# A change to a kernel

A Trainium2 kernel in raw Bass. Each change is traced through the code before it is run; then its result is given, and at the end why.

## The inputs

From the reference program:

~~~python
kernel_name = 'mk_decoder_preln_d2_seqx_r4_35be61'
~~~

The reference program's inputs, by name, type and shape:

~~~text
x: float32 [32, 128, 256]
ctx_1024: float32 [32, 128, 256]
mask_BxS2_bf1: bool [32, 128]
L0_attn_w_attn: float32 [768, 256]
L0_attn_b_attn: float32 [768]
L0_attn_w_proj: float32 [256, 256]
L0_attn_b_proj: float32 [256]
L0_attn_w_assign: float32 [64, 256]
L0_xattn_Wq: float32 [256, 256]
L0_xattn_bq: float32 [256]
L0_xattn_Wk: float32 [256, 256]
L0_xattn_bk: float32 [256]
L0_xattn_Wv: float32 [256, 256]
L0_xattn_bv: float32 [256]
L0_xattn_Wo: float32 [256, 256]
L0_xattn_bo: float32 [256]
L0_ffn_w_gate: float32 [1024, 256]
L0_ffn_w_up: float32 [1024, 256]
L0_ffn_w_down: float32 [256, 1024]
L1_attn_wq: float32 [256, 16, 16]
L1_attn_wk: float32 [256, 16, 16]
L1_attn_wv: float32 [256, 16, 16]
L1_attn_wo: float32 [256, 256]
L1_attn_omega: float32 [64, 16]
L1_attn_ln1_g: float32 [256]
L1_attn_ln1_b: float32 [256]
L1_attn_w1: float32 [256, 1024]
L1_attn_b1: float32 [1024]
L1_attn_w2: float32 [1024, 256]
L1_attn_b2: float32 [256]
L1_attn_ln2_g: float32 [256]
L1_attn_ln2_b: float32 [256]
L1_xattn_w_q: float32 [256, 256]
L1_xattn_w_k: float32 [256, 256]
L1_xattn_w_v: float32 [256, 256]
L1_xattn_w_o: float32 [256, 256]
L1_ffn_w1: float32 [8, 1024, 256]
L1_ffn_w2: float32 [8, 256, 512]
L1_ffn_router_w: float32 [8, 256]
~~~

## The kernel

This version passes the check below. Parts that the changes do not touch are left out, as marked.

~~~python
from contextlib import ExitStack
import numpy as np
import concourse.bass as bass
import concourse.mybir as mybir
F32 = mybir.dt.float32
BF16 = mybir.dt.bfloat16
U8 = mybir.dt.uint8
I32 = mybir.dt.int32
ALU = mybir.AluOpType
ACT = mybir.ActivationFunctionType
AX = mybir.AxisListType
P = 128
B, S, D = 32, 128, 256
CH = D // P
H, HD = 16, 16
HH = H // CH
VW = HD + 1
G = 4
GROUPS = B // G
UH = 4
UNITS = G * H // UH
NC = 32
GS = 64
KS = S + NC
KL = GS + NC
EPS = 1e-5
EPS_IN = 1e-6
ROUND = 1.5 * 2.0**23
MASK_FILL = -1e8
INNER = 1024
IC = INNER // P
# ... lines 32 to 37 stand in the diff
        self.sem = nc.alloc_semaphore(name)
        self.per_turn = per_turn
        if per_turn and start is None:
            nc.gpsimd.sem_inc(self.sem, per_turn)
    def at(self, r, k):
        return r * self.per_turn + k
class Ring:
    def __init__(self, ctx, nc, name, banks, jobs, skipped=None):
        self.banks = [ctx.enter_context(nc.psum_tensor(f"{name}_bank{b}", [P, 512], F32)) for b in range(banks)]
        self._filled = [nc.alloc_semaphore(f"{name}_filled{b}") for b in range(banks)]
        self._drained = [nc.alloc_semaphore(f"{name}_drained{b}") for b in range(banks)]
        self.place = {job: (i % banks, i // banks) for i, job in enumerate(jobs)}
        self.uses = [len(jobs[b::banks]) for b in range(banks)]
        skipped = len(jobs) if skipped is None else skipped
        for b in range(banks):
            for sem in (self._filled[b], self._drained[b]):
                nc.gpsimd.sem_inc(sem, len(range(b, skipped, banks)))
# ... lines 55 to 66 left out
def bc(ap, shape):
    return ap.to_broadcast(shape)
class Stream:
    def __init__(self, ctx, nc):
        def sb(n, s):
            return ctx.enter_context(nc.sbuf_tensor(n, s, F32))
        self.x = sb("stream", [P, B * D])
        self.mean = [sb(f"mean{i}", [P, B]) for i in range(2)]
        self.rstd = [sb(f"rstd{i}", [P, B]) for i in range(2)]
# ... lines 76 to 79 left out
def seq(r, t, width=D):
    return bass.ds(r * (G * width) + (t - G) * width, width)
def group(r, width):
    return bass.ds(r * (G * width) - G * width, G * width)
class Rows:
    def __init__(self, ctx, nc, name, dest, mean, rstd, eps):
        def sb(n, s):
            return ctx.enter_context(nc.sbuf_tensor(f"{name}_{n}", s, F32))
        self.dest, self.mean, self.rstd, self.eps = dest, mean, rstd, eps
        self.slot = sb("rows", [P, 2, D])
# ... lines 90 to 125 left out
class Region:
# ... lines 127 to 132 left out
    def take(self, *shape, dt=F32):
        per_word = 4 // np.dtype(mybir.dt.np(dt)).itemsize
        words = -(-int(np.prod(shape)) // per_word)
        assert self.taken + words <= self.raw.shape[1]
        flat = self.raw[:, self.taken:self.taken + words]
        self.taken += words
        if dt != F32:
            flat = flat.bitcast(dt)
        if len(shape) == 2:
            return flat.rearrange("p (a b) -> p a b", a=shape[0])
        return flat
class AttentionWeights:
    def __init__(self, nc, region, name, kind):
        self.name, self.kind = name, kind
# ... lines 147 to 160 left out
        self.loaded = Tally(nc, f"{name}_weights_loaded", 0)
        self.total = 16 * (4 + (4 if self.biased else 0) + (5 if self.own else 1) + (1 if kind == "masked" else 0))
# ... lines 163 to 185 left out
        self.loaded = Tally(nc, "bit_weights_loaded", 0)
# ... lines 187 to 191 left out
class PerformerWeights:
# ... lines 193 to 196 left out
        self.loaded = Tally(nc, "perf_weights_loaded", 0)
    def fetch(self, eng, io):
        for tile, key in ((self.wq, "wq"), (self.wk, "wk"), (self.wv, "wv"), (self.wo, "wo")):
            eng.dma_start(tile[:, :, :], io[f"perf_{key}"].rearrange("(c p) o -> p c o", p=P)).then_inc(self.loaded.sem, 16)
        eng.dma_start(self.omega[:, :], io["omega"]).then_inc(self.loaded.sem, 16)
        eng.dma_start(self.half_heads[:, :], io["half_heads"]).then_inc(self.loaded.sem, 16)
class MlpWeights:
    def __init__(self, nc, region):
        self.w1, self.w2, self.b1 = region.take(CH, INNER), region.take(IC, D), region.take(IC)
        self.g1, self.c1, self.g2, self.c2, self.b2 = (region.take(D) for _ in range(5))
        self.loaded = Tally(nc, "mlp_weights_loaded", 0)
    def fetch(self, eng, io):
        eng.dma_start(self.w1[:, :, :], io["mlp_w1"].rearrange("(c p) o -> p c o", p=P)).then_inc(self.loaded.sem, 16)
        eng.dma_start(self.w2[:, :, :], io["mlp_w2"].rearrange("(c p) o -> p c o", p=P)).then_inc(self.loaded.sem, 16)
        eng.dma_start(self.b1[:, :], io["mlp_b1"]).then_inc(self.loaded.sem, 16)
        for tile, key in ((self.g1, "ln1_g"), (self.c1, "ln1_b"), (self.g2, "ln2_g"), (self.c2, "ln2_b"), (self.b2, "b2")):
            eng.dma_start(tile[:, :], io[f"mlp_{key}"].partition_broadcast(P)).then_inc(self.loaded.sem, 16)
class RouterTables:
    def __init__(self, nc, region):
        self.router = region.take(CH, E)
# ... lines 217 to 228 stand in the diff
def load_phase(nc, st, io, ident, following):
    with ExitStack() as ctx:
        x_loaded = Tally(nc, "ld_x_loaded", 0)
        const_loaded = Tally(nc, "ld_const_loaded", 0)
        stats_ready = Tally(nc, "ld_stats_ready", 0)
        half_ready = Tally(nc, "ld_half_ready", 0)
        aggr_ready = Tally(nc, "ld_aggr_ready", 0)
        var_ready = Tally(nc, "ld_var_ready", 0)
        raw = ctx.enter_context(nc.sbuf_tensor("ld_raw", [P, B, 6], F32))
        mv = ctx.enter_context(nc.sbuf_tensor("ld_mv", [P, B, 2], F32))
        var = ctx.enter_context(nc.sbuf_tensor("ld_var", [P, B], F32))
        mhalf = ctx.enter_context(nc.sbuf_tensor("ld_mhalf", [P, B], F32))
        block = ctx.enter_context(nc.Block())
        @block.sync
        def _(sp):
            for q in range(4):
                n = B // 4
                sp.dma_start(st.x[:, q * n * D:(q + 1) * n * D].rearrange("p (n d) -> p n d", n=n),
                             io["x"].rearrange("(n p) d -> p n d", p=P)[:, q * n:(q + 1) * n, :]).then_inc(x_loaded.sem, 16)
            sp.dma_start(ident[:, :], io["ident"]).then_inc(const_loaded.sem, 16)
            sp.wait_ge(const_loaded.sem, 16)
        @block.scalar
        def _(act):
            following.fetch(act, io)
        @block.vector
        def _(dve):
            dve.wait_ge(x_loaded.sem, 64)
            for b in range(B):
                dve.bn_stats(raw[:, b, :], st.x[:, b * D:(b + 1) * D]).then_inc(stats_ready.sem, 1)
            dve.wait_ge(stats_ready.sem, B)
            for b in range(B):
                dve.bn_aggr(mv[:, b, :], raw[:, b, :]).then_inc(aggr_ready.sem, 1)
        @block.gpsimd
        def _(pool):
            pool.memset(mhalf[:, :], -0.5).then_inc(half_ready.sem, 1)
            pool.wait_ge(aggr_ready.sem, B)
            pool.tensor_copy(st.mean[0][:, :], mv[:, :, 0])
            pool.tensor_scalar(var[:, :], mv[:, :, 1], EPS, None, ALU.add).then_inc(var_ready.sem, 1)
            pool.wait_ge(var_ready.sem, 1)
            pool.wait_ge(half_ready.sem, 1)
            pool.tensor_tensor(st.rstd[0][:, :], var[:, :], mhalf[:, :], ALU.pow).then_inc(var_ready.sem, 1)
def attention_phase(nc, st, io, ident, name, kind, weights, following):
# ... lines 271 to 276 left out
    mean, rstd = st.mean[st.now], st.rstd[st.now]
# ... lines 278 to 286 left out
    with ExitStack() as ctx:
        def sb(n, s, dt=F32):
            return ctx.enter_context(nc.sbuf_tensor(f"{name}_{n}", s, dt))
        def tally(n, per, start=None):
            return Tally(nc, f"{name}_{n}", per, start)
        wq, wk, wv, wo, spread = weights.wq, weights.wk, weights.wv, weights.wo, weights.spread
        loaded, all_loaded = weights.loaded, weights.total
        if biased:
            bq, bk, bv, bo = weights.bq, weights.bk, weights.bv, weights.bo
        if own:
# ... lines 297 to 300 left out
            pair = sb("pair", [P, G * GS // 2])
# ... lines 302 to 311 left out
        xn = sb("xn", [P, G, D])
        xT = sb("xT", [P, CH, G, KC])
# ... lines 314 to 326 left out
        xn_ready = tally("xn_ready", G, 0)
# ... lines 328 to 338 left out
        rows = Rows(ctx, nc, name, st.x, mean_next, rstd_next, EPS)
# ... lines 340 to 343 left out
        block = ctx.enter_context(nc.Block())
        @block.sync
        def _(sp):
            if own:
                following.fetch(sp, io)
            else:
                context = io["ctx"].rearrange("(n p) d -> p n d", p=P)
                sp.dma_start(cin[:, :, :], context[:, 0:G, :]).then_inc(ctx_loaded.sem, 16)
                if kind == "masked":
                    sp.dma_start(mrow[:, :], io["mask"][1, :].partition_broadcast(P)).then_inc(ctx_loaded.sem, 16)
                following.fetch(sp, io)
                with sp.Fori(1, GROUPS, 1) as r:
                    sp.wait_ge(wide.filled(("cT", CH - 1)), wide.full(r - 1, ("cT", CH - 1)))
                    sp.dma_start(cin[:, :, :], context[:, bass.ds(r * G, G), :]).then_inc(ctx_loaded.sem, 16)
                    if kind == "masked":
                        sp.wait_ge(mask_ready.sem, mask_ready.at(r - 1, 1))
                        sp.dma_start(mrow[:, :].rearrange("p (a k) -> p a k", a=1),
                                     io["mask"][bass.ds(r + 1, 1), :].partition_broadcast(P)).then_inc(ctx_loaded.sem, 16)
# ... lines 362 to 404 left out
        def _(pe):
# ... lines 406 to 425 left out
            def prepare(r, part):
# ... lines 427 to 453 left out
                if own and part in (4, 5):
                    for t in range((part - 4) * 2, (part - 4) * 2 + 2):
                        pe.wait_ge(wide.drained(("v", t)), wide.free(r, ("v", t)))
                        for rows, at, n in ((0, 0, GS), (0, GS, GS), (GS, S, NC)):
                            col = D if at == GS else 0
# ... lines 459 to 470 left out
            def attend(r, more):
# ... lines 472 to 502 left out
                def values(u):
# ... lines 504 to 508 left out
                    for h in range(UH):
                        col = (g * UH + h) * VW
# ... lines 511 to 597 left out
        def _(dve):
# ... lines 599 to 606 left out
            def prepare_self(r, part):
                pairs = [P, G * GS // 2, 2]
                logits = wide.bank("logits")[:, 0:G * GS].rearrange("p (n k) -> p n k", k=2)
                e2, w2 = (a[:, :, :].rearrange("p t (n k) -> p (t n) k", k=2) for a in (expo, wts))
# ... lines 611 to 627 left out
                    dve.tensor_reduce(pair[:, :], e2, AX.X, ALU.add).then_inc(wide.drained("logits"), 1)
# ... lines 629 to 714 left out
def bitlinear_phase(nc, st, io, weights, following):
    mean, rstd = st.mean[st.now], st.rstd[st.now]
# ... lines 717 to 719 left out
    with ExitStack() as ctx:
        def sb(n, s, dt=F32):
            return ctx.enter_context(nc.sbuf_tensor(f"bit_{n}", s, dt))
        def tally(n, per, start=None):
# ... lines 724 to 726 left out
        rawf, identb, loaded = weights.raw, weights.identb, weights.loaded
# ... lines 728 to 730 left out
        xn = sb("xn", [P, G, D])
# ... lines 732 to 755 left out
        rows = Rows(ctx, nc, "bit", st.x, st.mean[st.now ^ 1], st.rstd[st.now ^ 1], EPS)
# ... lines 757 to 760 left out
        block = ctx.enter_context(nc.Block())
        @block.sync
        def _(sp):
            following.fetch(sp, io)
        @block.gpsimd
        def _(pool):
            rows.pool_start(pool)
            pool.memset(ones[:, :], 1.0).then_inc(ones_ready.sem, 1)
            pool.wait_ge(wstep.sem, 1)
            with pool.Fori(1, GROUPS + 1, 1) as r:
                for s in range(1, STEPS):
                    if s - 1 < G - 1:
                        t = s - 1
                        pool.wait_ge(hr_ready.sem, hr_ready.at(r, t + 1))
                        before = (r, ("hT", t - 2)) if t >= 2 else (r - 1, ("hT", t + 2))
                        pool.wait_ge(turned.filled(before[1]), turned.full(*before))
                        pool.tensor_tensor(hq[:, t % 2, :], h[:, t % 2, :], bc(round_col[:, :], [P, INNER]),
                                           ALU.subtract).then_inc(hq_ready.sem, 1)
                    if 0 <= s - 4 < G:
                        rows.store(pool, r, s - 4)
                rows.store_stats(pool, r)
        @block.tensor
        def _(pe):
# ... lines 784 to 788 left out
            def prepare(r):
# ... lines 790 to 792 left out
                for t in range(G):
                    for c in range(CH):
                        col = c * G * S + t * S
# ... lines 796 to 908 left out
                dve.tensor_scalar(xqT[:, :, :].rearrange("p c k -> p (c k)"), turned.bank("xT")[:, :].bitcast(BF16),
                                  127.0, -128.0, ALU.min, ALU.max).then_inc(turned.drained("xT"), 1)
# ... lines 911 to 974 left out
def performer_phase(nc, st, io, ident, y, weights, following):
    mean, rstd = st.mean[st.now], st.rstd[st.now]
# ... lines 977 to 983 left out
    with ExitStack() as ctx:
        def sb(n, s, dt=F32):
            return ctx.enter_context(nc.sbuf_tensor(f"perf_{n}", s, dt))
        def tally(n, per, start=None):
            return Tally(nc, f"perf_{n}", per, start)
        wq, wk, wv, wo, loaded = weights.wq, weights.wk, weights.wv, weights.wo, weights.loaded
        omega, half_heads = weights.omega, weights.half_heads
        floor = sb("floor", [P, 1])
        xn = sb("xn", [P, G, D])
        kept = sb("kept", [P, G, D])
        xT = sb("xT", [P, CH, G * S])
# ... lines 995 to 1006 left out
        xn_ready = tally("xn_ready", G, 0)
# ... lines 1008 to 1015 left out
        rows = Rows(ctx, nc, "perf", y, st.mean_in, st.rstd_in, EPS_IN)
# ... lines 1017 to 1020 left out
        block = ctx.enter_context(nc.Block())
        @block.sync
        def _(sp):
            following.fetch(sp, io)
        @block.gpsimd
        def _(pool):
            rows.pool_start(pool)
            pool.memset(v[:, :, :, HD:VW], 1.0).then_inc(const_ready.sem, 1)
            pool.memset(kv[:, :, :, :], 0.0).then_inc(const_ready.sem, 1)
            pool.memset(floor[:, :], 1e-6 * NF ** 0.5).then_inc(const_ready.sem, 1)
            pool.wait_ge(const_ready.sem, 3)
            with pool.Fori(1, GROUPS + 1, 1) as r:
                for s in range(STEPS):
                    if s < UNITS:
                        pool.wait_ge(ex_ready.sem, ex_ready.at(r, s + 1))
                        flat = f[:, s % FS, :, :].rearrange("p h m -> p (h m)")
                        pool.tensor_tensor(flat, flat, bc(floor[:, :], [P, HH * NF]), ALU.add).then_inc(f_ready.sem, 1)
                    if s >= 12 and (s - 12) % 4 == 0 and (s - 12) // 4 < G:
                        t = (s - 12) // 4
                        rows.store(pool, r, t)
                rows.store_stats(pool, r)
        @block.tensor
        def _(pe):
# ... lines 1044 to 1051 left out
            def prepare(r, part):
# ... lines 1053 to 1075 left out
                if part == 4:
                    pe.wait_ge(square_ready.sem, square_ready.at(r, 2 * CH))
                    pe.wait_ge(wide.drained("squares"), wide.free(r, "squares"))
                    for t in range(G):
                        for w in range(2):
                            for c in range(CH):
                                col = (t * 2 + w) * H + c * HH
# ... lines 1083 to 1085 left out
            def attend(r, more):
# ... lines 1087 to 1094 left out
                def use(u):
# ... lines 1096 to 1103 left out
                    for j in range(4):
                        pair = c * 4 + j
# ... lines 1106 to 1113 left out
                def combine(u):
# ... lines 1115 to 1120 left out
                    for j in range(4):
                        pair = c * 4 + j
# ... lines 1123 to 1272 left out
def mlp_phase(nc, st, io, ident, y, weights, following):
    wide = [("hT", k) for k in range(IC)] + [("xT", c) for c in range(CH)]
    with ExitStack() as ctx:
        def sb(n, s, dt=F32):
            return ctx.enter_context(nc.sbuf_tensor(f"mlp_{n}", s, dt))
        def tally(n, per, start=None):
            return Tally(nc, f"mlp_{n}", per, start)
        w1, w2, b1, loaded = weights.w1, weights.w2, weights.b1, weights.loaded
# ... lines 1281 to 1297 left out
        rows = Rows(ctx, nc, "mlp", st.x, st.mean[st.now ^ 1], st.rstd[st.now ^ 1], EPS)
        hid = Ring(ctx, nc, "mlp_hid", 4, wide, skipped=IC)
        outs = Ring(ctx, nc, "mlp_outs", 4, list(range(G)))
        block = ctx.enter_context(nc.Block())
        @block.sync
        def _(sp):
            following.fetch(sp, io)
# ... lines 1305 to 1377 left out
        def _(dve):
# ... lines 1379 to 1392 left out
            def layer(r, more):
# ... lines 1394 to 1413 left out
                for t in range(G):
                    rows.wait_slot(dve, r, t)
                    dve.tensor_tensor(rows.slot[:, t % 2, :], st.x[:, seq(r, t)], z[:, t, :], ALU.add).then_inc(x_ready.sem, 1)
                    rows.take_stats(dve, r, t, x_ready.sem, x_ready.at(r, t + 1))
# ... lines 1418 to 1422 left out
class Tile:
    def __init__(self, r, c):
        self.number = r * 2 + c
        self.slot = c % 2
        self.use = r + c // 2
        self.exists = isinstance(r, int) is False or 0 <= c < TILES
HEAD = 5
def tile_steps(eng, step, tail):
    for c in range(HEAD):
        step(0, c)
    with eng.Fori(1, (TILES - HEAD) // 2 + 1, 1) as r:
        for j in range(2):
            step(r, HEAD - 2 + j)
    for c in range(TILES, TILES + tail):
# ... lines 1437 to 1463 stand in the diff
            def _(dve):
                def turn(r):
# ... lines 1466 to 1475 stand in the diff
            @block.gpsimd
            def _(pool):
                pool.wait_ge(zero_stored.sem, 16)
                def turn(r):
                    for k in range(2):
                        pool.wait_ge(zero_stored.sem, 16)
                        wait_count(pool, sent[k].sem, sent[k].at(r, -2 * G * 16))
                        pool.tensor_copy(index[:, k, :].rearrange("p (t w) -> p t w", w=2),
                                         place[:, bass.ds(r * (2 * G) + (k - 2) * G, G), :]).then_inc(index_ready[k].sem, 1)
                        pool.wait_ge(zero_stored.sem, 16)
                        pool.wait_ge(index_ready[k].sem, index_ready[k].at(r, 0))
                        pool.wait_ge(xn_ready[k].sem, xn_ready[k].at(r, 0))
                        for t in range(G):
# ... lines 1489 to 1552 stand in the diff
            return ctx.enter_context(nc.sbuf_tensor(f"route_{n}", s, dt))
        router, loaded = tables.router, tables.loaded
        xn, xT = sb("xn", [P, 2, G, D]), sb("xT", [P, 2, CH, G * S])
        zero_ready = Tally(nc, "route_zero_ready", 0)
        xn_ready = [Tally(nc, f"route_xn_ready{k}", G) for k in range(2)]
        turned = Ring(ctx, nc, "route_turned", 4, [(k, c) for k in range(2) for c in range(CH)])
        ring = Ring(ctx, nc, "route_logits", 2, list(range(2)))
# ... lines 1560 to 1567 stand in the diff
                sp.dma_start(w2[:, :].rearrange("p (e c o) -> p e c o", e=E, c=EC)[:, e],
# ... lines 1569 to 1578 stand in the diff
                        pe.wait_ge(turned.drained((k, c)), turned.free(r, (k, c)))
                        for t in range(G):
                            pe.wait_ge(xn_ready[k].sem, xn_ready[k].at(r, t + 1))
                            mm = pe.transpose(turned.bank((k, c))[:, t * P:(t + 1) * P], xn[:, k, t, c * P:(c + 1) * P], ident[:, :])
                        mm.then_inc(turned.filled((k, c)), 1)
                for k in range(2):
# ... lines 1585 to 1593 left out
        def _(act):
            with act.Fori(1, GROUPS // 2 + 1, 1) as r:
                for k in range(2):
                    for c in range(CH):
                        act.wait_ge(turned.filled((k, c)), turned.full(r, (k, c)))
                        act.wait_ge(ring.filled(k), ring.free(r, k))
                        act.copy(xT[:, k, c, :], turned.bank((k, c))[:, :]).then_inc(turned.drained((k, c)), 1)
        @block.vector
        def _(dve):
            with dve.Fori(1, GROUPS // 2 + 1, 1) as r:
                for k in range(2):
                    g = r * 2 + (k - 1)
                    for t in range(G):
                        dve.tensor_scalar(xn[:, k, t, :], st.x[:, seq(g, t)], mean[:, seq(g, t, 1)],
                                          rstd[:, seq(g, t, 1)], ALU.subtract, ALU.mult).then_inc(xn_ready[k].sem, 1)
                for k in range(2):
                    g = r * 2 + (k - 1)
                    dve.wait_ge(ring.filled(k), ring.full(r, k))
                    dve.tensor_scalar(logits[:, group(g, E)], ring.bank(k)[:, 0:G * E], 1.0, None, ALU.mult).then_inc(ring.drained(k), 1)
def sort_stage(nc, logits, tables, weight, place, owner):
    with ExitStack() as ctx:
        def sb(n, s, dt=F32):
            return ctx.enter_context(nc.sbuf_tensor(f"sort_{n}", s, dt))
        PAD = B // 2
        EPAD = E // 2
        earlier, tile_no, before, loaded = tables.earlier, tables.tile_no, tables.before, tables.loaded
        ones = sb("ones", [P, P], BF16)
        chosen = sb("chosen", [P, B * E], BF16)
        top, total, recip = sb("top", [P, B]), sb("total", [P, B]), sb("recip", [P, B])
# ... lines 1623 to 1626 left out
        run = [sb(f"run{i}", [P, PAD + B, E]) for i in range(2)]
        need = [sb(f"need{i}", [P, EPAD + E]) for i in range(2)]
        base = sb("base", [P, E])
        slot = sb("slot", [P, B, E])
# ... lines 1631 to 1636 left out
        chosen_ready, counted = Tally(nc, "sort_chosen_ready", 0), Tally(nc, "sort_counted", 0)
        step = Tally(nc, "sort_step", 0)
        before_bank = ctx.enter_context(nc.psum_tensor("sort_before_bank", [P, 512], F32))
        total_bank = ctx.enter_context(nc.psum_tensor("sort_total_bank", [P, 512], F32))
        block = ctx.enter_context(nc.Block())
        @block.gpsimd
        def _(pool):
            pool.memset(ones[:, :], 1.0).then_inc(cleared.sem, 1)
            for i in range(2):
                pool.memset(run[i][:, 0:PAD, :], 0.0).then_inc(cleared.sem, 1)
# ... lines 1647 to 1653 stand in the diff
            pe.matmul(total_bank[:, 0:B * E], ones[:, :], chosen[:, :], start=True, stop=True).then_inc(counted.sem, 1)
        @block.scalar
        def _(act):
            act.wait_ge(route_step.sem, 2)
            act.activation(prob[:, :, :], prob[:, :, :], ACT.Exp).then_inc(exp_ready.sem, 1)
        @block.vector
        def _(dve):
            each = logits[:, :].rearrange("p (b e) -> p b e", e=E)
            dve.tensor_reduce(top[:, :], each, AX.X, ALU.max).then_inc(route_step.sem, 1)
            dve.wait_ge(route_step.sem, 1)
            dve.tensor_tensor(prob[:, :, :], each, bc(top[:, :, None], [P, B, E]), ALU.subtract).then_inc(route_step.sem, 1)
            dve.wait_ge(exp_ready.sem, 1)
            dve.tensor_reduce(total[:, :], prob[:, :, :], AX.X, ALU.add).then_inc(route_step.sem, 1)
            dve.wait_ge(route_step.sem, 3)
# ... lines 1668 to 1674 stand in the diff
            dve.tensor_tensor(tied[:, :, :, :], other, this, ALU.is_equal).then_inc(route_step.sem, 1)
            flat_above, flat_tied = (a[:, :, :, :].rearrange("p t i j -> p t (i j)") for a in (above, tied))
            dve.wait_ge(route_step.sem, 7)
            dve.tensor_tensor(flat_tied, flat_tied, bc(before[:, :, :], [P, B, E * E]), ALU.mult).then_inc(route_step.sem, 1)
            dve.wait_ge(route_step.sem, 8)
# ... lines 1680 to 1688 left out
            for w in range(2):
                dve.scalar_tensor_tensor(kept_prob[w][:, :, :], rank[:, :, :], float(w), prob[:, :, :],
                                         ALU.is_equal, ALU.mult).then_inc(route_step.sem, 1)
# ... lines 1692 to 1712 left out
            for reach in (1, 2, 4):
                dve.wait_ge(step.sem, n)
                dve.tensor_tensor(need[1 - at][:, EPAD:], need[at][:, EPAD:], need[at][:, EPAD - reach:EPAD + E - reach],
                                  ALU.add).then_inc(step.sem, 1)
                at, n = 1 - at, n + 1
            dve.wait_ge(step.sem, n)
            dve.tensor_scalar(base[:, :], need[at][:, EPAD - 1:EPAD + E - 1], float(P), None, ALU.mult).then_inc(step.sem, 1)
            dve.tensor_tensor(slot[:, :, :], before_bank[:, 0:B * E].rearrange("p (b e) -> p b e", e=E),
                              run_end[:, PAD - 1:PAD + B - 1, :], ALU.add).then_inc(step.sem, 1)
            dve.tensor_tensor(reached[:, :, :], bc(tile_no[:, :, None], [P, TILES, E]),
                              bc(need[at][:, None, EPAD:], [P, TILES, E]), ALU.is_ge).then_inc(step.sem, 1)
            dve.wait_ge(step.sem, n + 3)
            dve.tensor_tensor(slot[:, :, :], slot[:, :, :], bc(base[:, None, :], [P, B, E]), ALU.add).then_inc(step.sem, 1)
            dve.tensor_reduce(count[:, :], reached[:, :, :], AX.X, ALU.add).then_inc(step.sem, 1)
            dve.wait_ge(step.sem, n + 5)
            for w in range(2):
                dve.tensor_tensor(mine[w][:, :, :].rearrange("p b e -> p (b e)"), slot[:, :, :].rearrange("p b e -> p (b e)"),
                                  flag[w][:, :], ALU.mult).then_inc(step.sem, 1)
            dve.tensor_scalar(owner[:, :], count[0:1, :], float(E - 1), None, ALU.min)
            dve.wait_ge(step.sem, n + 7)
            for w in range(2):
# ... lines 1734 to 1740 stand in the diff
        def bank(n):
# ... lines 1742 to 1756 stand in the diff
            def step(r, c):
# ... lines 1758 to 1771 stand in the diff
                t = Tile(r, c)
                if t.exists:
                    pe.wait_ge(x_loaded[t.slot], (t.use + 1) * 16)
                    wait_count(pe, x_kept, t.number)
                    for k in range(CH):
                        mm = pe.transpose(xT_bank[:, k * P:(k + 1) * P], xr[:, t.slot, k * P:(k + 1) * P], ident[:, :])
                    mm.then_inc(x_turned, 1)
                t = Tile(r, c - 1)
                if t.exists:
                    e = pe.value_load(owner[0:1, bass.ds(t.number, 1)], min_val=0, max_val=E - 1)
                    pe.wait_ge(x_kept, t.number + 1)
                    for banks, col, full, drained in ((gate_bank, 0, gate_full, silu_ready), (up_bank, EI, up_full, y_ready)):
                        wait_count(pe, drained, t.number - 1)
                        for k in range(CH):
                            mm = pe.matmul(banks[t.slot][:, :], xT[:, t.slot, k * P:(k + 1) * P],
                                           w1[:, bass.ds(e * W1 + (k * 2 * EI + col), EI)], start=(k == 0), stop=(k == CH - 1))
                        mm.then_inc(full, 1)
                t = Tile(r, c - 2)
                if t.exists:
                    pe.wait_ge(y_ready, t.number + 1)
                    wait_count(pe, y_kept, t.number)
                    for k in range(EC):
                        mm = pe.transpose(yT_bank[:, k * P:(k + 1) * P], y[:, t.slot, k * P:(k + 1) * P], ident[:, :])
                    mm.then_inc(y_turned, 1)
                t = Tile(r, c - 3)
# ... lines 1797 to 1803 stand in the diff
                    mm.then_inc(res_full, 1)
            pe.wait_ge(w_loaded.sem, 16 * 2 * E)
            tile_steps(pe, step, 3)
        @block.scalar
        def _(act):
            def step(r, c):
                t = Tile(r, c)
                if t.exists:
                    act.wait_ge(x_turned, t.number + 1)
                    wait_count(act, up_full, t.number - 1)
                    act.copy(xT[:, t.slot, :], xT_bank[:, 0:CH * P]).then_inc(x_kept, 1)
                t = Tile(r, c - 1)
                if t.exists:
                    act.wait_ge(gate_full, t.number + 1)
                    wait_count(act, y_ready, t.number - 1)
                    act.activation(sg[:, t.slot, :], gate_bank[t.slot][:, :], ACT.Silu).then_inc(silu_ready, 1)
                t = Tile(r, c - 2)
                if t.exists:
                    act.wait_ge(y_turned, t.number + 1)
                    wait_count(act, res_full, t.number - 1)
                    act.copy(yT[:, t.slot, :], yT_bank[:, :]).then_inc(y_kept, 1)
            tile_steps(act, step, 2)
        @block.vector
        def _(dve):
            def step(r, c):
                t = Tile(r, c - 1)
                if t.exists:
                    dve.wait_ge(up_full, t.number + 1)
# ... lines 1832 to 1842 stand in the diff
        ident = ctx.enter_context(nc.sbuf_tensor("ident", [P, P], F32))
        st = Stream(ctx, nc)
        even = Region(ctx, nc, "weights_even", 3 * CH * INNER + P // 2)
        odd = Region(ctx, nc, "weights_odd", 4 * CH * D + 3 * D)
        w_self = AttentionWeights(nc, even.restart(), "self", "self")
# ... lines 1848 to 1852 left out
        tables = RouterTables(nc, even.restart())
# ... lines 1854 to 1868 left out
        block = ctx.enter_context(nc.Block())
        @block.sync
        def _(sp):
            sp.dma_start(out.rearrange("(n p) d -> p n d", p=P), st.x[:, :].rearrange("p (n d) -> p n d", n=B)).then_inc(stored.sem, 16)
            sp.wait_ge(stored.sem, 16)
def tables():
# ... lines 1875 to 1882 left out
    rows = np.tile(rot, (HH, 1))
# ... lines 1884 to 1891 left out
    parts, rest = np.zeros((P, 1), np.float32), np.float64(-MASK_FILL)
    for i in range(3):
        parts[i] = np.float32(np.float64(rest).astype(bf16))
        rest -= np.float64(parts[i, 0])
    assert rest == 0
    return {
        "ident": np.eye(P, dtype=np.float32),
        "identb": np.eye(P, dtype=np.float32).astype(bf16),
# ... lines 1900 to 1905 stand in the diff
def chunked(vec):
    return vec.reshape(-1, P).T
def layout(a):
    swap = np.arange(D).reshape(-1, 2)[:, ::-1].reshape(-1)
    io = dict(tables())
    io["x"] = a["x"].reshape(B * S, D)
    io["ctx"] = a["ctx_1024"].reshape(B * S, D)
    mask = a["mask_BxS2_bf1"].reshape(GROUPS, G * S).view(np.uint8)
    io["mask"] = np.concatenate([mask[:1], mask])
# ... lines 1915 to 1939 left out
def kernel(**inputs):
# ... lines 1941 to 1944 left out
    io = {n: nc.dram_tensor(f"in_{n}", v.shape, mybir.dt.from_np(v.dtype), kind="ExternalInput").ap()
          for n, v in arrays.items()}
    out = nc.dram_tensor("out_0", (B * S, D), F32, kind="ExternalOutput").ap()
    program(nc, io, out)
    got = run_bass_kernel_spmd(nc, [{f"in_{n}": v for n, v in arrays.items()}], core_ids=[0])
    return got.results[0]["out_0"].reshape(B, S, D)
~~~

## The check

Each version is built for the chip and then run in the instruction-level simulator with its race detector on. The run must end, and the outputs must be finite and agree with the reference within bounds. A version can fail by a data race, a semaphore race, a deadlock, NaN or inf, wrong values, a read of memory that it has not written, or a refusal by the build. The simulator fills memory that was never written with NaN and refuses most reads of bytes that still belong to an earlier tile.

## Change 1, to the kernel above

~~~diff
--- before.py
+++ after.py
@@ -32,6 +32,7 @@
 NF = 64
 E, EI = 8, 512
 EC = EI // P
+ROW = D + 2
 TILES = (2 * B * S + E * (P - 1)) // P
 class Tally:
     def __init__(self, nc, name, per_turn, start=None):
@@ -217,12 +218,17 @@
         self.earlier = region.take(P, dt=BF16)
         self.tile_no = region.take(TILES)
         self.before = region.take(1, E * E)
+        self.home = region.take(2 * B)
+        self.spare = region.take(1)
         self.loaded = Tally(nc, "moe_tables_loaded", 0)
+        self.total = 16 * 6
     def fetch(self, eng, io):
         eng.dma_start(self.router[:, :, :], io["router"].rearrange("(c p) e -> p c e", p=P)).then_inc(self.loaded.sem, 16)
         eng.dma_start(self.earlier[:, :], io["earlier"]).then_inc(self.loaded.sem, 16)
         eng.dma_start(self.tile_no[:, :], io["tile_no"]).then_inc(self.loaded.sem, 16)
         eng.dma_start(self.before[:, 0, :], io["before"]).then_inc(self.loaded.sem, 16)
+        eng.dma_start(self.home[:, :], io["home"]).then_inc(self.loaded.sem, 16)
+        eng.dma_start(self.spare[:, :], io["spare"]).then_inc(self.loaded.sem, 16)
 def wait_count(eng, sem, count):
     if not isinstance(count, int) or count > 0:
         eng.wait_ge(sem, count)
@@ -1437,27 +1443,28 @@
         step(0, c)
 def experts_phase(nc, st, io, ident, out, tables):
     mean, rstd = st.mean[st.now], st.rstd[st.now]
-    slot_x = nc.dram_tensor("slot_x", (TILES * P, D), F32, kind="Internal").ap()
-    slot_y = nc.dram_tensor("slot_y", (TILES * P, D), F32, kind="Internal").ap()
+    slot_x = nc.dram_tensor("slot_x", (TILES * P, ROW), F32, kind="Internal").ap()
+    pair = nc.dram_tensor("pair", (2 * B * S + P, D), F32, kind="Internal").ap()
     W1, W2 = CH * 2 * EI, EC * D
     with ExitStack() as ctx:
         def keep(n, s, dt=F32):
             return ctx.enter_context(nc.sbuf_tensor(f"moe_{n}", s, dt))
         w1, w2 = keep("w1", [P, E * W1]), keep("w2", [P, E * W2])
         logits = keep("logits", [P, B * E])
-        zero = keep("zero", [P, 1, D])
+        unused = keep("unused", [P, 1, ROW])
         weight = [keep(f"weight{w}", [P, B]) for w in range(2)]
         place = keep("place", [P, B, 2], I32)
         owner = keep("owner", [1, TILES], I32)
         w_loaded = Tally(nc, "moe_weights_loaded", 0)
         zero_stored = Tally(nc, "moe_zero_stored", 0)
-        route_stage(nc, st, io, ident, logits, tables, zero, w1, w2, w_loaded, slot_x, zero_stored)
+        route_stage(nc, st, io, ident, logits, tables, unused, w1, w2, w_loaded, slot_x, zero_stored)
         sort_stage(nc, logits, tables, weight, place, owner)
         with ExitStack() as ctx2:
-            xn = ctx2.enter_context(nc.sbuf_tensor("scatter_xn", [P, 2, G, D], F32))
+            xn = ctx2.enter_context(nc.sbuf_tensor("scatter_xn", [P, 2, G, 2, ROW], F32))
             index = ctx2.enter_context(nc.sbuf_tensor("scatter_index", [P, 2, 2 * G], I32))
             xn_ready = [Tally(nc, f"scatter_xn_ready{k}", 1, 0) for k in range(2)]
             index_ready = [Tally(nc, f"scatter_index_ready{k}", 1, 0) for k in range(2)]
+            row_step = Tally(nc, "scatter_row_step", 4 * (G + 2))
             sent = [Tally(nc, f"scatter_sent{k}", 2 * G * 16, 0) for k in range(2)]
             block = ctx2.enter_context(nc.Block())
             @block.vector
@@ -1466,10 +1473,16 @@
                     for k in range(2):
                         g = r * 2 + (k - 1)
                         wait_count(dve, sent[k].sem, sent[k].at(r, -2 * G * 16))
-                        for t in range(G):
-                            norm = dve.tensor_scalar(xn[:, k, t, :], st.x[:, seq(g, t)], mean[:, seq(g, t, 1)],
-                                                     rstd[:, seq(g, t, 1)], ALU.subtract, ALU.mult)
-                        norm.then_inc(xn_ready[k].sem, 1)
+                        for w in range(2):
+                            for t in range(G):
+                                dve.tensor_scalar(xn[:, k, t, w, 0:D], st.x[:, seq(g, t)], mean[:, seq(g, t, 1)],
+                                                  rstd[:, seq(g, t, 1)], ALU.subtract, ALU.mult).then_inc(row_step.sem, 1)
+                            dve.tensor_scalar(xn[:, k, :, w, D], tables.home[:, bass.ds(g * G + (w * B - G), G)], 1.0, None,
+                                              ALU.mult).then_inc(row_step.sem, 1)
+                            dve.tensor_scalar(xn[:, k, :, w, D + 1], weight[w][:, group(g, 1)], 1.0, None,
+                                              ALU.mult).then_inc(row_step.sem, 1)
+                        dve.wait_ge(row_step.sem, row_step.at(r, (k + 1) * 2 * (G + 2)))
+                        dve.sem_inc(xn_ready[k].sem, 1)
                 turn(1)
                 with dve.Fori(2, GROUPS // 2 + 1, 1) as r:
                     turn(r)
@@ -1489,64 +1502,48 @@
                             for w in range(2):
                                 col = 2 * t + w
                                 pool.indirect_dma_start(slot_x, bass.IndirectOffsetOnAxis(index[:, k, col:col + 1], 0),
-                                                        xn[:, k, t, :], None).then_inc(sent[k].sem, 16)
+                                                        xn[:, k, t, w, :], None).then_inc(sent[k].sem, 16)
                 turn(1)
                 with pool.Fori(2, GROUPS // 2 + 1, 1) as r:
                     turn(r)
                 for k in range(2):
                     pool.wait_ge(sent[k].sem, sent[k].at(GROUPS // 2, 0))
-        tiles_stage(nc, ident, w1, w2, W1, W2, owner, w_loaded, slot_x, slot_y)
+        tiles_stage(nc, ident, w1, w2, W1, W2, owner, w_loaded, slot_x, pair)
         with ExitStack() as ctx2:
-            got = [ctx2.enter_context(nc.sbuf_tensor(f"gather_got{w}", [P, 2, G, D], F32)) for w in range(2)]
-            index = ctx2.enter_context(nc.sbuf_tensor("gather_index", [P, 2, 2 * G], I32))
-            index_ready = [Tally(nc, f"gather_index_ready{k}", 1, 0) for k in range(2)]
-            arrived = [Tally(nc, f"gather_arrived{k}", 2 * G * 16, 0) for k in range(2)]
-            first_added = [Tally(nc, f"gather_first_added{k}", G) for k in range(2)]
-            added = [Tally(nc, f"gather_added{k}", 1) for k in range(2)]
+            res = ctx2.enter_context(nc.sbuf_tensor("sum_res", [P, 2, 2, G * D], F32))
+            arrived = [Tally(nc, f"sum_arrived{k}", 32, 0) for k in range(2)]
+            first_added = [Tally(nc, f"sum_first_added{k}", 1) for k in range(2)]
+            added = [Tally(nc, f"sum_added{k}", 1) for k in range(2)]
             out_stored = Tally(nc, "out_stored", 0)
             block = ctx2.enter_context(nc.Block())
-            @block.gpsimd
-            def _(pool):
-                with pool.Fori(1, GROUPS // 2 + 1, 1) as r:
+            @block.sync
+            def _(sp):
+                rows = pair.rearrange("(n p) d -> p n d", p=P)
+                with sp.Fori(1, GROUPS // 2 + 1, 1) as r:
                     for k in range(2):
-                        pool.wait_ge(zero_stored.sem, 16)
-                        pool.wait_ge(added[k].sem, added[k].at(r, 0))
-                        pool.tensor_copy(index[:, k, :].rearrange("p (t w) -> p t w", w=2),
-                                         place[:, bass.ds(r * (2 * G) + (k - 2) * G, G), :]).then_inc(index_ready[k].sem, 1)
-                        pool.wait_ge(zero_stored.sem, 16)
-                        pool.wait_ge(index_ready[k].sem, index_ready[k].at(r, 0))
-                        for t in range(G):
-                            for w in range(2):
-                                col = 2 * t + w
-                                pool.indirect_dma_start(got[w][:, k, t, :], None, slot_y,
-                                                        bass.IndirectOffsetOnAxis(index[:, k, col:col + 1], 0)).then_inc(arrived[k].sem, 16)
+                        sp.wait_ge(added[k].sem, added[k].at(r, 0))
+                        for w in range(2):
+                            sp.dma_start(res[:, k, w, :].rearrange("p (n d) -> p n d", d=D),
+                                         rows[:, bass.ds(r * (2 * G) + (w * B + (k - 2) * G), G), :]).then_inc(arrived[k].sem, 16)
             @block.vector
             def _(dve):
                 with dve.Fori(1, GROUPS // 2 + 1, 1) as r:
                     for k in range(2):
-                        g = r * 2 + (k - 1)
+                        here = st.x[:, group(r * 2 + (k - 1), D)]
                         dve.wait_ge(arrived[k].sem, arrived[k].at(r, 0))
-                        for w in range(2):
-                            for t in range(G):
-                                if w == 1:
-                                    dve.wait_ge(first_added[k].sem, first_added[k].at(r, t + 1))
-                                here = st.x[:, seq(g, t)]
-                                add = dve.scalar_tensor_tensor(here, got[w][:, k, t, :], weight[w][:, seq(g, t, 1)], here,
-                                                               ALU.mult, ALU.add)
-                                if w == 0:
-                                    add.then_inc(first_added[k].sem, 1)
-                        add.then_inc(added[k].sem, 1)
-            @block.sync
-            def _(sp):
+                        dve.tensor_tensor(here, here, res[:, k, 0, :], ALU.add).then_inc(first_added[k].sem, 1)
+                        dve.wait_ge(first_added[k].sem, first_added[k].at(r, 1))
+                        dve.tensor_tensor(here, here, res[:, k, 1, :], ALU.add).then_inc(added[k].sem, 1)
+            @block.scalar
+            def _(act):
                 rows = out.rearrange("(n p) d -> p n d", p=P)
-                with sp.Fori(1, GROUPS // 2 + 1, 1) as r:
+                with act.Fori(1, GROUPS // 2 + 1, 1) as r:
                     for k in range(2):
-                        g = r * 2 + (k - 1)
-                        sp.wait_ge(added[k].sem, added[k].at(r, 1))
-                        sp.dma_start(rows[:, bass.ds(r * (2 * G) + (k - 2) * G, G), :],
-                                     st.x[:, group(g, D)].rearrange("p (n d) -> p n d", d=D)).then_inc(out_stored.sem, 16)
-                sp.wait_ge(out_stored.sem, 16 * GROUPS)
-def route_stage(nc, st, io, ident, logits, tables, zero, w1, w2, w_loaded, slot_x, zero_stored):
+                        act.wait_ge(added[k].sem, added[k].at(r, 1))
+                        act.dma_start(rows[:, bass.ds(r * (2 * G) + (k - 2) * G, G), :],
+                                      st.x[:, group(r * 2 + (k - 1), D)].rearrange("p (n d) -> p n d", d=D)).then_inc(out_stored.sem, 16)
+                act.wait_ge(out_stored.sem, 16 * GROUPS)
+def route_stage(nc, st, io, ident, logits, tables, unused, w1, w2, w_loaded, slot_x, zero_stored):
     mean, rstd = st.mean[st.now], st.rstd[st.now]
     with ExitStack() as ctx:
         def sb(n, s, dt=F32):
@@ -1560,8 +1557,8 @@
         block = ctx.enter_context(nc.Block())
         @block.sync
         def _(sp):
-            sp.wait_ge(zero_ready.sem, 1)
-            sp.dma_start(slot_x.rearrange("(n p) d -> p n d", p=P), bc(zero[:, :, :], [P, TILES, D])).then_inc(zero_stored.sem, 16)
+            sp.wait_ge(zero_ready.sem, 2)
+            sp.dma_start(slot_x.rearrange("(n p) d -> p n d", p=P), bc(unused[:, :, :], [P, TILES, ROW])).then_inc(zero_stored.sem, 16)
             for e in range(E):
                 sp.dma_start(w1[:, :].rearrange("p (e c o) -> p e c o", e=E, c=CH)[:, e],
                              io["moe_w1"][e].rearrange("(c p) o -> p c o", p=P)).then_inc(w_loaded.sem, 16)
@@ -1569,10 +1566,13 @@
                              io["moe_w2"][e].rearrange("(c p) o -> p c o", p=P)).then_inc(w_loaded.sem, 16)
         @block.gpsimd
         def _(pool):
-            pool.memset(zero[:, :, :], 0.0).then_inc(zero_ready.sem, 1)
+            pool.memset(unused[:, :, :], 0.0).then_inc(zero_ready.sem, 1)
+            pool.wait_ge(zero_ready.sem, 1)
+            pool.wait_ge(loaded.sem, tables.total)
+            pool.tensor_copy(unused[:, 0, D:D + 1], tables.spare[:, :]).then_inc(zero_ready.sem, 1)
         @block.tensor
         def _(pe):
-            pe.wait_ge(loaded.sem, 64)
+            pe.wait_ge(loaded.sem, tables.total)
             with pe.Fori(1, GROUPS // 2 + 1, 1) as r:
                 for k in range(2):
                     for c in range(CH):
@@ -1647,7 +1647,7 @@
                 pool.memset(need[i][:, 0:EPAD], 0.0).then_inc(cleared.sem, 1)
         @block.tensor
         def _(pe):
-            pe.wait_ge(loaded.sem, 64)
+            pe.wait_ge(loaded.sem, tables.total)
             pe.wait_ge(cleared.sem, 5)
             pe.wait_ge(chosen_ready.sem, 1)
             pe.matmul(before_bank[:, 0:B * E], earlier[:, :], chosen[:, :], start=True, stop=True).then_inc(counted.sem, 1)
@@ -1668,7 +1668,7 @@
             dve.reciprocal(recip[:, :], total[:, :]).then_inc(route_step.sem, 1)
             dve.wait_ge(route_step.sem, 4)
             dve.tensor_tensor(prob[:, :, :], prob[:, :, :], bc(recip[:, :, None], [P, B, E]), ALU.mult).then_inc(route_step.sem, 1)
-            dve.wait_ge(loaded.sem, 64)
+            dve.wait_ge(loaded.sem, tables.total)
             dve.wait_ge(route_step.sem, 5)
             other, this = (bc(a, [P, B, E, E]) for a in (prob[:, :, None, :], prob[:, :, :, None]))
             dve.tensor_tensor(above[:, :, :, :], other, this, ALU.is_gt).then_inc(route_step.sem, 1)
@@ -1734,7 +1734,7 @@
                 dve.tensor_reduce(position[:, w, :], mine[w][:, :, :], AX.X, ALU.add).then_inc(step.sem, 1)
             dve.wait_ge(step.sem, n + 9)
             dve.tensor_copy(place[:, :, :].rearrange("p b w -> p w b"), position[:, :, :])
-def tiles_stage(nc, ident, w1, w2, W1, W2, owner, w_loaded, slot_x, slot_y):
+def tiles_stage(nc, ident, w1, w2, W1, W2, owner, w_loaded, slot_x, pair):
     with ExitStack() as ctx:
         def sb(n, s, dt=F32):
             return ctx.enter_context(nc.sbuf_tensor(f"tile_{n}", s, dt))
@@ -1742,15 +1742,19 @@
             return ctx.enter_context(nc.psum_tensor(f"tile_{n}_bank", [P, 512], F32))
         def signal(n):
             return nc.alloc_semaphore(f"tile_{n}")
-        xr, xT = sb("rows", [P, 2, D]), sb("xT", [P, 2, CH * P])
+        xr, xT = sb("rows", [P, 2, ROW]), sb("xT", [P, 2, CH * P])
+        tag = sb("tag", [P, 2, 2])
+        home, weight = sb("home", [P, 2], I32), sb("weight", [P, 2])
         sg, y, yT = sb("silu", [P, 2, EI]), sb("y", [P, 2, EI]), sb("yT", [P, 2, EI])
         res = sb("result", [P, 2, D])
         xT_bank, yT_bank = bank("xT"), bank("yT")
         gate_bank, up_bank, res_bank = ([bank(f"{n}{s}") for s in range(2)] for n in ("gate", "up", "res"))
         x_turned, x_kept, gate_full, up_full = signal("x_turned"), signal("x_kept"), signal("gate_full"), signal("up_full")
         silu_ready, y_ready, y_turned, y_kept = signal("silu_ready"), signal("y_ready"), signal("y_turned"), signal("y_kept")
-        res_full, res_kept = signal("res_full"), signal("res_kept")
-        x_loaded, res_stored = ([signal(f"{n}{s}") for s in range(2)] for n in ("x_loaded", "res_stored"))
+        res_full = signal("res_full")
+        tag_kept, home_ready, weight_ready = signal("tag_kept"), signal("home_ready"), signal("weight_ready")
+        res_kept = [signal(f"res_kept{s}") for s in range(2)]
+        x_loaded, res_sent = ([signal(f"{n}{s}") for s in range(2)] for n in ("x_loaded", "res_sent"))
         block = ctx.enter_context(nc.Block())
         @block.sync
         def _(sp):
@@ -1758,14 +1762,22 @@
                 t = Tile(r, c)
                 if t.exists:
                     wait_count(sp, x_turned, t.number - 1)
+                    wait_count(sp, tag_kept, t.number - 1)
                     sp.dma_start(xr[:, t.slot, :], slot_x[bass.ds(t.number * P, P), :]).then_inc(x_loaded[t.slot], 16)
-                t = Tile(r, c - 5)
+            tile_steps(sp, step, 0)
+        @block.gpsimd
+        def _(pool):
+            pool.wait_ge(w_loaded.sem, 16 * 2 * E)
+            def step(r, c):
+                t = Tile(r, c - HEAD)
                 if t.exists:
-                    sp.wait_ge(res_kept, t.number + 1)
-                    sp.dma_start(slot_y[bass.ds(t.number * P, P), :], res[:, t.slot, :]).then_inc(res_stored[t.slot], 16)
-            tile_steps(sp, step, 5)
+                    pool.wait_ge(w_loaded.sem, 16 * 2 * E)
+                    pool.wait_ge(res_kept[t.slot], r + ((c - HEAD) // 2 + 1))
+                    pool.indirect_dma_start(pair, bass.IndirectOffsetOnAxis(home[:, t.slot:t.slot + 1], 0),
+                                            res[:, t.slot, :], None).then_inc(res_sent[t.slot], 16)
+            tile_steps(pool, step, HEAD)
             for s in range(2):
-                sp.wait_ge(res_stored[s], 16 * len(range(s, TILES, 2)))
+                pool.wait_ge(res_sent[s], 16 * len(range(s, TILES, 2)))
         @block.tensor
         def _(pe):
             def step(r, c):
@@ -1797,7 +1809,7 @@
                 if t.exists:
                     e = pe.value_load(owner[0:1, bass.ds(t.number, 1)], min_val=0, max_val=E - 1)
                     pe.wait_ge(y_kept, t.number + 1)
-                    wait_count(pe, res_kept, t.number - 1)
+                    wait_count(pe, res_kept[t.slot], t.use)
                     for k in range(EC):
                         mm = pe.matmul(res_bank[t.slot][:, 0:D], yT[:, t.slot, k * P:(k + 1) * P],
                                        w2[:, bass.ds(e * W2 + k * D, D)], start=(k == 0), stop=(k == EC - 1))
@@ -1832,11 +1844,26 @@
                     dve.wait_ge(silu_ready, t.number + 1)
                     wait_count(dve, y_turned, t.number - 1)
                     dve.tensor_tensor(y[:, t.slot, :], sg[:, t.slot, :], up_bank[t.slot][:, :], ALU.mult).then_inc(y_ready, 1)
+                t = Tile(r, c - 2)
+                if t.exists:
+                    wait_count(dve, res_sent[t.slot], t.use * 16)
+                    dve.wait_ge(tag_kept, t.number + 1)
+                    dve.tensor_copy(home[:, t.slot:t.slot + 1], tag[:, t.slot, 0:1]).then_inc(home_ready, 1)
+                    dve.tensor_copy(weight[:, t.slot:t.slot + 1], tag[:, t.slot, 1:2]).then_inc(weight_ready, 1)
+                t = Tile(r, c)
+                if t.exists:
+                    dve.wait_ge(x_loaded[t.slot], (t.use + 1) * 16)
+                    wait_count(dve, home_ready, t.number - 1)
+                    wait_count(dve, weight_ready, t.number - 1)
+                    dve.tensor_copy(tag[:, t.slot, :], xr[:, t.slot, D:ROW]).then_inc(tag_kept, 1)
                 t = Tile(r, c - 3)
                 if t.exists:
                     dve.wait_ge(res_full, t.number + 1)
-                    wait_count(dve, res_stored[t.slot], t.use * 16)
-                    dve.tensor_copy(res[:, t.slot, :], res_bank[t.slot][:, 0:D]).then_inc(res_kept, 1)
+                    dve.wait_ge(home_ready, t.number + 1)
+                    dve.wait_ge(weight_ready, t.number + 1)
+                    wait_count(dve, res_sent[t.slot], t.use * 16)
+                    dve.tensor_scalar(res[:, t.slot, :], res_bank[t.slot][:, 0:D], weight[:, t.slot:t.slot + 1], None,
+                                      ALU.mult).then_inc(res_kept[t.slot], 1)
             tile_steps(dve, step, 3)
 def program(nc, io, out, phases=(0, 6)):
     with ExitStack() as ctx:
@@ -1900,6 +1927,8 @@
         "rot_q": rows[:, q_pos], "rot_k": rot_k, "heads": heads, "parts": parts,
         "half_heads": 0.5 * heads, "before": np.tile(np.tril(np.ones((E, E), np.float32), -1).reshape(1, -1), (P, 1)),
         "earlier": np.triu(np.ones((P, P), np.float32), 1).astype(bf16),
+        "home": np.arange(2 * B, dtype=np.float32) * S + np.arange(P, dtype=np.float32)[:, None],
+        "spare": np.arange(P, dtype=np.float32)[:, None] + 2 * B * S,
         "tile_no": np.tile(np.arange(TILES, dtype=np.float32), (P, 1)),
         "causal": np.where(seen > 0, 0.0, -1e30).astype(bf16),
     }
~~~

### Trace

1. The hunks, in order.
   - `ROW = D + 2` = 258.
   - `RouterTables` gains `home` [P,64] and `spare` [P,1], and `total` = 96.
   - `slot_x` rows widen to 258 and `pair` (8320 rows) replaces `slot_y`; `unused` replaces `zero`.
   - Scatter: `xn` becomes [P,2,G,2,ROW], with `row_step`.
   - The gather is replaced by plain loads into `res`, with stores moved to the scalar queue.
   - Route: `unused` is filled by a memset plus a copy, and `zero_ready` goes to 2.
   - Three waits of 64 become `tables.total`.
   - Tiles: `tag`, `home`, `weight`; `res_kept` and `res_sent` per slot; a scatter from gpsimd; three new DVE pieces.
   - The host tables `home` and `spare`.

2. Tables. Six fetches of 16 give 96, the value waited on. `home[p,col]` = 128·col + p, at most 8191. `spare` runs 8192..8319, inside 8320 rows. Both are float32, exact below 2^24. The printed takes add 65 words to a region of 6208. Closed.

3. Fill. The pool memsets, waits `zero_ready` 1 and `loaded` 96, then copies `spare` into column D. SP waits for 2. An empty slot therefore carries x = 0, home 8192+p, weight 0. The scatter waits `zero_stored` 16 first.

4. Scatter rows. `row_step` has per_turn 24 and a prefill of 24. At r=1, k=0 there are 12 increments: 36 = `at(1,12)`. At k=1 it is 48 = `at(1,24)`; at r=2, k=0 it is 60. At r=4, k=1 it is 4·24+24 = 120. Each wait needs every increment issued so far. Then `dve.sem_inc(xn_ready[k].sem, 1)` gives r, and the pool waits `at(r, 0)` = r. Overwriting `xn` needs `sent` = 128(r−1), which is all eight DMAs of that half.

5. Are the home columns right? `g` counts from 1, so at g=1, w=0 the start is 0; at g=8, w=1 it is 32+32−4 = 60, ending at 63. Sequence b of choice w gets row (w·32+b)·128+p, and the sum stage reads `rows` at column w·B + b. These match.

6. Tile numbering. `TILES` = 9208//128 = 71. Five head steps cover 0..4; r = 1..33 covers 5..70. On the pool, c=3 uses `Tile(r,-2)`, number 2r−2, slot 0; its wait is r + (−1+1) = r, and at r=1 that is one `res_kept[0]`. c=4 gives slot 1 and also r. In the tail c=71 is tile 66, wait 34; c=75 is tile 70, wait 36. Slot 0 has 36 tiles and slot 1 has 35, as the final waits require.

7. Is `xr` overwritten before its tag is read? SP waits `x_turned` and `tag_kept` at t−1, so tiles up to t−2 have both been read. `tag[:, slot]` is rewritten after `home_ready` and `weight_ready` reach t−1, covering t−2. The reader `dve.wait_ge(tag_kept, t.number + 1)` orders the read-after-write on DVE, which the Trainium skill's DVE page says the drain does not do. Closed.

8. Is `home` or `weight` changed under a pending scatter? Copying tile t's pair waits `res_sent[slot]` = use·16, so tile t−2's scatter has landed, and its `tensor_scalar` before it. Tile t's `tensor_scalar` waits both ready counts at t+1. Home is copied as float into I32 by DVE, legal in SBUF. The pool's wait on `res_kept` follows `home_ready` on DVE. Closed.

9. Deadlock? DVE at step c first needs `up_full` for c−1, then `res_sent` for c−4. That scatter follows `res_kept` for c−4, produced at DVE step c−1. The load for c needs `tag_kept` for c−2 only. PE's result matmul for c−3 waits `res_kept[slot]` = use, tile c−5, made at step c−2. No cycle.

10. Do scatters of different tiles hit the same `pair` row? Used rows are unique. Empty slots at partition p all name 8192+p, so two tiles with an empty slot at p share a row; inside one DMA each p is distinct. Are DMAs t and t+1 ordered? `res_kept` for t+1 comes at step t+4, where DVE has already handled the home of t+2, which waited `res_sent` for t. So DMA t lands before DMA t+1 issues.

11. The tail of step 10. At c=73, tile 71 does not exist, so that wait is skipped. Tile 70's result waits only for tile 68 (use 35 on slot 0). DMAs 69 and 70 may therefore be in flight together, and the Trainium skill's DMA page says one queue does not order two DMAs. If the routing needs at most 70 tiles, tile 70 is all empty, and tile 69 probably holds empty slots too, so spare rows may be written twice without order. Both write 0·0 = 0, and nobody reads those rows. Only a detector that follows runtime row indices of indirect writes could see the pair. The scatter into `slot_x` already keeps eight unordered indirect writes to one tensor in flight, with disjoint rows, so a whole-tensor view of same-queue indirect writes is not what this check applies. Left open as a risk.

12. Sum stage. `arrived` 32r counts both loads. `added` prefilled with 1 lets r=1 start, and later loads wait for the second add. `first_added.at(r,1)` = r+1 orders the two adds. The store waits `added` r+1, which is the second add of that half. The pool's final `res_sent` waits precede the block's end, so `pair` rows 0..8191 are written.

13. Space: `xn` is 16512 B where the old gather held 16384 B; growth is small. PSUM stays at 8 banks.

14. Weighing. Counts, rows and slots all agree. The riskiest access is the repeated write of the spare rows of `pair`; the `res_sent` wait before the home copy closes it for every pair but 69 and 70, where the values are equal and unread. The forecast is a pass, with a data race on those rows as the alternative.

Verdict before the run: it passes the check (chance of passing: 66 in 100).

### Result

The version failed with a data race.

~~~text
RaceCondition: Single-core race (core 0)
WRITE(pair) without proper synchronization with prior op WRITE(pair) that updates tile_res_sent1 to 560, but this WRITE only waited on tile_res_sent1 >= 544 since its last clear or decrement (36 increments before that are not counted). Both are SDMA packets (numbered per (queue, engine) ring, over the whole run, in the order their producers registered them): prior is packet #133 on SWDGE queue 0 (qPoolDynamic) engine 0; current is packet #134 on SWDGE queue 0 (qPoolDynamic) engine 0: same ring (engine 0), but no packet from #133 up to (not including) #134 carries DMB or WB, and a bit on the la [cut]
Prior Instruction I-10023 :  PL DMACopy out=[dt.float32@pair_set:[[256, 8320], [1, 256]]] in=[dt.float32@tile_result_set+256:[[512, 128], [1, 256]], dt.int32@tile_home_set+1:[[2, 128], [1, 1]], R[Pool_last_index_10021]] queue=qPoolDynamic mode=Copy oob_is_err=True cce_op=AluOpType.bypass single_packet=False ant_dge_precooked=False  update:S[tile_res_sent1]+=16
Current Instruction I-10028 :  PL DMACopy out=[dt.float32@pair_set:[[256, 8320], [1, 256]]] in=[dt.float32@tile_result_set:[[512, 128], [1, 256]], dt.int32@tile_home_set:[[2, 128], [1, 1]], R[Pool_last_index_10026]] queue=qPoolDynamic mode=Copy oob_is_err=True cce_op=AluOpType.bypass single_packet=False ant_dge_precooked=False  update:S[tile_res_sent0]+=16
~~~

## Trying a fix

Step 11 already found this fault. The prior write is the scatter of tile 69, which takes `tile_res_sent1` to 560. The current write, from `tile_res_sent0`'s tile 70, is ordered only after 544, which is tile 67. Equal, unread spare values do not excuse it.

~~~diff
--- before.py
+++ after.py
@@ -1774,4 +1774,6 @@
                     pool.wait_ge(w_loaded.sem, 16 * 2 * E)
                     pool.wait_ge(res_kept[t.slot], r + ((c - HEAD) // 2 + 1))
+                    if c == TILES + HEAD - 1:
+                        pool.wait_ge(res_sent[1 - t.slot], 16 * (TILES // 2))
                     pool.indirect_dma_start(pair, bass.IndirectOffsetOnAxis(home[:, t.slot:t.slot + 1], 0),
                                             res[:, t.slot, :], None).then_inc(res_sent[t.slot], 16)
~~~

At c=75 the pool now waits for `res_sent[1]` to reach 16·35 = 560, all of tile 69's increments, before it issues tile 70. Earlier neighbours are ordered through the home copy of tile t+2, so one wait suffices. Tile 69 is already issued, so no deadlock arises, and no memory is added. The remaining risk is a fault in the sum stage that this race hid; its counts and rows agree, so a pass is likely. Chance of passing: 88 in 100.

The patched version passed the check.

The pass confirms that tiles 69 and 70 were the only unordered pair the check objected to, and the check found no second fault behind them. The wait cures the fault: tile 70's scatter is issued only after tile 69's has landed. It gives up the overlap of those two scatters and nothing else of the change. The patched version was not run on a chip.

## Why change 1 failed

The rule that decides the case is in the message: two DMA writes that overlap need an order, here a wait on the first one's completion, and a shared ring does not replace it. The DMA page of the Trainium skill agrees.

Before the change, each tile stored to its own rows of `slot_y`, so two result writes in flight could not overlap. The change gave all empty slots of a partition one row of `pair`.

On a chip (not run) only the checker objects: both writes are zero, and the sum stage reads columns 0 to 63 of `rows`, never a spare row.

The trace in hindsight. The forecast was wrong. Step 11 had the very pair and left it open as a risk, but discounted it with "Both write 0·0 = 0, and nobody reads those rows". The check's data race is two overlapping accesses, at least one of them a write, that nothing orders; equal or unread values are no exception in it.

The same step doubted that the detector follows row indices. Its own example did not settle that: the eight unordered scatters into `slot_x` have disjoint rows, so either rows are followed or such writes are ignored, and the forecast of a pass leaned on the second. The runs point to the first: the same check let those scatters go and stopped at the ones into `pair`. Step 14 then ranked a located, unordered overlap below a pass.

Step 10's ordering for earlier tiles holds by the waits traced there, and the patched version, which adds a wait for the last tile alone, passes. The counts of steps 4, 6 and 12 recount correctly. That tiles 69 and 70 share an empty partition depends on the routing; the report bears it out if rows are followed.

To carry over. When indirect scatters send padding to shared dummy rows, check the last tiles, where the slot-reuse wait that ordered earlier scatters has no successor. An unordered overlap of the writes of two DMAs, there or elsewhere, is a race to this check even if the values are equal and never read.
